# A change to a kernel

A Trainium2 kernel in Tile for eight cores. Each change is traced through the code before it is run; then its result is given, and at the end why.

## The inputs

From the reference program:

~~~python
kernel_name = 'mk_audio_tower_d1_tok_aud1d512_r4_1fe26c'
~~~

The reference program's inputs, by name, type and shape, before any split over the cores:

~~~text
x: bfloat16 [64, 5000]
L0_tok_weight: bfloat16 [16, 5000, 128]
L0_tok_bias: bfloat16 [16, 128]
L0_tok_mask: bfloat16 [5000, 128]
L0_attn_gamma: bfloat16 [128]
L0_attn_w_qkv: bfloat16 [128, 1536]
L0_attn_b_qkv: bfloat16 [1536]
L0_attn_w_a: bfloat16 [128, 512]
L0_attn_b_a: bfloat16 [512]
L0_attn_w_out: bfloat16 [512, 128]
L0_attn_b_out: bfloat16 [128]
L0_ffn_Ws: bfloat16 [128, 8]
L0_ffn_bs: bfloat16 [8]
L0_ffn_W1: bfloat16 [8, 128, 512]
L0_ffn_b1: bfloat16 [8, 512]
L0_ffn_W2: bfloat16 [8, 512, 128]
L0_ffn_b2: bfloat16 [8, 128]
~~~

## The kernel

This version passes the check below.

~~~python
import concourse.bass as bass
import concourse.tile as tile
from concourse import mybir
from concourse.masks import make_identity
BF = mybir.dt.bfloat16
F32 = mybir.dt.float32
U32 = mybir.dt.uint32
ALU = mybir.AluOpType
ACTF = mybir.ActivationFunctionType
PSUM = bass.MemoryType.PSUM
NOSYNC = mybir.DependencyClass.NoSync
ALL = [list(range(8))]
G8 = ("core_a", "core_b", "hbm")
CH = 5
NQ = 125
QA = 112
E = 16
B = 64
T = 128
GROUPS = (2, 2, 3, 3, 2, 1, 1, 1, 1)
BANKS = ((0, 8), (8, 14), (14, 16))
def input_shard_spec():
    return {
        "x": (None, G8),
        "L0_tok_weight": (None, G8, None),
        "L0_tok_mask": (G8, None),
    }
def after(tc, dma, inst, why, cls=mybir.DependencyClass.Sync):
    tc.add_manual_dep(dma.ins, inst.ins.name,
                      mybir.DependencyInfo(cls, mybir.DependencyReason.DATA), reason=why)
def kernel(tc, ins, outs):
    nc = tc.nc
    x, W, mask = ins["x"], ins["L0_tok_weight"], ins["L0_tok_mask"]
    out = outs[0]
    W1, W2 = ins["L0_ffn_W1"], ins["L0_ffn_W2"]
    flat = "p a b -> p (a b)"
    with tc.sbuf_pool(name="sb", bufs=1) as sb, tc.tile_pool(name="ps", bufs=1, space=PSUM) as ps:
        wz = sb.tile([128, 512], BF, name="wz")
        nc.vector.memset(wz[:], 0.0)
        nwarm = [0]
        def keep_warm(n, tag):
            if n:
                nwarm[0] += 1
                wp = ps.tile([128, 512], F32, name=f"wp{nwarm[0]}", tag=tag)
                for _ in range(n):
                    nc.tensor.matmul(wp[:], wz[:, :128], wz[:], start=True, stop=True)
        with tc.manual_schedule(engines={mybir.EngineType.PE, mybir.EngineType.DVE, mybir.EngineType.Activation, mybir.EngineType.SP}):
            wv = W[:, :, :].rearrange("e (q c) p -> q e (c p)", c=CH)
            mview = mask[:, :].rearrange("(q c) p -> q (c p)", c=CH)
            wt = sb.tile([128, E, CH * 128], BF, name="wt")
            mk = sb.tile([128, CH * 128], BF, name="mk")
            xs = sb.tile([B, NQ * CH], BF, name="xs")
            nc.scalar.dma_start(out=xs[:], in_=x[:, :])
            nc.sync.dma_start(out=mk[:QA], in_=mview[:QA])
            nc.scalar.dma_start(out=mk[QA:NQ], in_=mview[QA:])
            nc.sync.dma_start(out=wt[:QA, 0:2], in_=wv[:QA, 0:2])
            nc.scalar.dma_start(out=wt[QA:NQ, 0:4], in_=wv[QA:, 0:4])
            nc.sync.dma_start(out=wt[:QA, 2:4], in_=wv[:QA, 2:4])
            nc.scalar.dma_start(out=wt[QA:NQ, 4:], in_=wv[QA:, 4:])
            nc.scalar.preload_act_table_set("natural_log_exp_and_others")
            e0 = 0
            for n in GROUPS:
                if e0 >= 4:
                    nc.sync.dma_start(out=wt[:QA, e0:e0 + n], in_=wv[:QA, e0:e0 + n])
                e0 += n
            wa = sb.tile([128, 512], BF, name="wa")
            nc.sync.dma_start(out=wa[:], in_=ins["L0_attn_w_a"][:, :])
            wqkv = sb.tile([128, 1536], BF, name="wqkv")
            nc.sync.dma_start(out=wqkv[:], in_=ins["L0_attn_w_qkv"][:, :])
            ident = sb.tile([128, 128], BF, name="ident")
            make_identity(nc, ident[:])
            ones = sb.tile([1, 128], BF, name="ones")
            nc.vector.memset(ones[:], 1.0)
            sel = sb.tile([E, 8, E], BF, name="sel")
            nc.gpsimd.tensor_copy(out=sel[:], in_=ident[:E, :E].unsqueeze(1).to_broadcast([E, 8, E]))
            cen = sb.tile([128, 128], BF, name="cen")
            cen_i = nc.gpsimd.tensor_scalar(out=cen[:], in0=ident[:], scalar1=-1.0 / 128.0, scalar2=None, op0=ALU.add)
            tb = sb.tile([E, 128], BF, name="tb")
            after(tc, nc.gpsimd.dma_start(out=tb[:], in_=ins["L0_tok_bias"][:, :]), cen_i, 'issue order', NOSYNC)
            rows = sb.tile([1, 1536 + 512 + 128 + 8 + 128], BF, name="rows")
            off = {}
            o = 0
            for nm, n in (("L0_attn_b_qkv", 1536), ("L0_attn_b_a", 512), ("L0_attn_b_out", 128),
                          ("L0_ffn_bs", 8), ("L0_attn_gamma", 128)):
                after(tc, nc.gpsimd.dma_start(out=rows[:, o:o + n], in_=ins[nm][:].unsqueeze(0)), cen_i, 'issue order', NOSYNC)
                off[nm] = o
                o += n
            def row(nm, a, n):
                return rows[:, off[nm] + a:off[nm] + a + n]
            wsr = sb.tile([128, 8], BF, name="wsr")
            after(tc, nc.gpsimd.dma_start(out=wsr[:], in_=ins["L0_ffn_Ws"][:, :]), cen_i, 'issue order', NOSYNC)
            b1 = sb.tile([8, 512], BF, name="b1")
            after(tc, nc.gpsimd.dma_start(out=b1[:], in_=ins["L0_ffn_b1"][:, :]), cen_i, 'issue order', NOSYNC)
            b2 = sb.tile([8, 128], BF, name="b2")
            after(tc, nc.gpsimd.dma_start(out=b2[:], in_=ins["L0_ffn_b2"][:, :]), cen_i, 'issue order', NOSYNC)
            avg = sb.tile([128, 128], BF, name="avg")
            nc.vector.memset(avg[:], 1.0 / 128.0)
            tiny = sb.tile([128, 1], F32, name="tiny")
            nc.vector.memset(tiny[:], 1e-36)
            epsb = sb.tile([128, 1], F32, name="epsb")
            nc.vector.memset(epsb[:], 1e-5)
            tri = sb.tile([128, 8, 16], BF, name="tri")
            nc.vector.memset(tri[:], 1.0)
            nc.gpsimd.affine_select(out=tri[:], in_=tri[:], compare_op=ALU.is_ge, fill=0.0, base=0,
                                    pattern=[[16, 8], [1, 16]], channel_multiplier=-1)
            nc.gpsimd.affine_select(out=tri[:], in_=tri[:], compare_op=ALU.is_ge, fill=0.0, base=0,
                                    pattern=[[-16, 8], [0, 16]], channel_multiplier=1)
            cm = sb.tile([128, 64], BF, name="cm")
            trif = tri[:].rearrange(flat)
            for g in range(2):
                nc.gpsimd.tensor_copy(out=cm[g * 64:(g + 1) * 64], in_=trif[g * 64:(g + 1) * 64, g * 64:(g + 1) * 64])
            io8 = sb.tile([128, 8], F32, name="io8")
            nc.gpsimd.iota(io8[:], pattern=[[1, 8]], base=0, channel_multiplier=0,
                           allow_small_or_imprecise_dtypes=True)
            onesq = sb.tile([128, 128], BF, name="onesq")
            nc.vector.memset(onesq[:], 1.0)
            pk = sb.tile([8, 2], F32, name="pk")
            nc.gpsimd.tensor_tensor(out=pk[:], in0=ident[:8, 0:2], in1=ident[:8, 2:4], op=ALU.add)
            nc.gpsimd.tensor_tensor(out=pk[:], in0=pk[:], in1=ident[:8, 4:6], op=ALU.add)
            nc.gpsimd.tensor_tensor(out=pk[:], in0=pk[:], in1=ident[:8, 6:8], op=ALU.add)
            dia = sb.tile([128, 8, 128], BF, name="dia")
            for e in range(8):
                nc.scalar.activation(out=dia[:, e], in_=ident[:], func=ACTF.Copy, scale=float(e + 1), bias=-1.0)
            keep_warm(5, "b7")
            xtp = ps.tile([128, CH, B], BF, name="xtp", tag="b0")
            xv = xs[:].rearrange("b (q c) -> b c q", c=CH)
            for c in range(CH):
                nc.tensor.transpose(xtp[:NQ, c], xv[:, c], ident[:B, :B])
            xt = sb.tile([128, CH, B], BF, name="xt")
            nc.vector.tensor_copy(out=xt[:NQ], in_=xtp[:NQ])
            keep_warm(5, "b7")
            hp = [ps.tile([128, b - a, B], F32, name=f"hp{i}", tag=t)
                  for i, ((a, b), t) in enumerate(zip(BANKS, ("b1", "b2", "b3")))]
            mine = sb.tile([128, B, E], BF, name="mine")
            recv = sb.tile([128, 8 * T], BF, name="recv")
            e0 = 0
            bk = 0
            for gi, n in enumerate(GROUPS):
                wm = sb.tile([128, n, CH * 128], BF, name=f"wm{gi}")
                nc.vector.tensor_tensor(out=wm[:NQ], in0=wt[:NQ, e0:e0 + n],
                                        in1=mk[:NQ].unsqueeze(1).to_broadcast([NQ, n, CH * 128]), op=ALU.mult)
                for k in range(n):
                    e = e0 + k
                    a, b = BANKS[bk]
                    for c in range(CH):
                        nc.tensor.matmul(hp[bk][:, e - a], wm[:NQ, k, c * 128:(c + 1) * 128], xt[:NQ, c],
                                         start=(e == a and c == 0), stop=(e == b - 1 and c == CH - 1),
                                         skip_group_check=True)
                    if e == b - 1:
                        dst = mine[:, :, a:b].rearrange("p b e -> p e b")
                        if bk < 2:
                            nc.scalar.copy(out=dst, in_=hp[bk][:])
                        else:
                            nc.vector.tensor_copy(out=dst, in_=hp[bk][:])
                        bk += 1
                e0 += n
                keep_warm((1, 2, 2, 1, 0, 0, 0, 0, 0)[gi], "b7")
            with tc.collective(replica_groups=ALL, shared_outs=[recv[:]], sems=1) as cc:
                (rs,) = cc.sems
                inc = cc.remote_dma_broadcast_einops(recv[:], mine[:].rearrange("p b e -> p (b e)"), remote_sem=rs,
                                                     rearrange="R p (S t) -> S p (R t)")
                cc.wait_inc(rs, inc, acquire=[recv[:]])
            bt = sb.tile([128, 128], BF, name="bt")
            btp = ps.tile([128, 128], F32, name="btp", tag="b5")
            nc.tensor.matmul(btp[:], tb[:], sel[:].rearrange("k a b -> k (a b)"), start=True, stop=True)
            nc.scalar.copy(out=bt[:], in_=btp[:])
            gp = ps.tile([128, 17], F32, name="gp", tag="b0")
            nc.tensor.matmul(gp[:, 0:1], row("L0_attn_gamma", 0, 128), ones[:, :1], start=True, stop=False,
                             skip_group_check=True)
            nc.tensor.matmul(gp[:, 1:9], ones[:], row("L0_ffn_bs", 0, 8), start=False, stop=False, skip_group_check=True)
            nc.tensor.matmul(gp[:, 9:17], cen[:], wsr[:], start=False, stop=True, skip_group_check=True)
            gps = sb.tile([128, 17], F32, name="gps")
            nc.scalar.copy(out=gps[:], in_=gp[:, 0:17])
            gam = gps[:, 0:1]
            bsb = gps[:, 1:9]
            wsc = gps[:, 9:17]
            qp = ps.tile([128, 4, 128], F32, name="qp", tag="b3")
            kp = ps.tile([128, 4, 128], F32, name="kp", tag="b4")
            vp = ps.tile([128, 512], F32, name="vp", tag="b6")
            az = ps.tile([128, 512], F32, name="az", tag="b1")
            nc.tensor.matmul(vp[:], ones[:], row("L0_attn_b_qkv", 1024, 512), start=True, stop=False)
            for c in range(4):
                nc.tensor.matmul(kp[:, c], row("L0_attn_b_qkv", 512 + c * 128, 128), ones[:], start=(c == 0), stop=False,
                                 skip_group_check=True)
            nc.tensor.matmul(az[:], ones[:], row("L0_attn_b_a", 0, 512), start=True, stop=False)
            for c in range(4):
                nc.tensor.matmul(qp[:, c], row("L0_attn_b_qkv", c * 128, 128), ones[:], start=(c == 0), stop=False,
                                 skip_group_check=True)
            keep_warm(3, "b7")
            blocks = [bt[:]] + [recv[:, r * T:(r + 1) * T] for r in range(8)]
            hc = ps.tile([128, 128], F32, name="hc", tag="b5")
            for i, blk in enumerate(blocks):
                red = nc.tensor.matmul(hc[:], cen[:], blk, start=(i == 0), stop=(i == 8))
            sq = sb.tile([128, 128], BF, name="sq")
            nc.scalar.activation(out=sq[:], in_=hc[:], func=ACTF.Square)
            gh = sb.tile([128, 128], F32, name="gh")
            nc.vector.tensor_scalar(out=gh[:], in0=hc[:], scalar1=gam, scalar2=None, op0=ALU.mult)
            keep_warm(1, "b7")
            var = ps.tile([128, 128], F32, name="var", tag="b0")
            nc.tensor.matmul(var[:], avg[:], sq[:], start=True, stop=True)
            lv = sb.tile([128, 128], F32, name="lv")
            nc.scalar.activation(out=lv[:], in_=var[:], func=ACTF.Ln, bias=tiny[:])
            sbc = sb.tile([128, 128], F32, name="sbc")
            nc.scalar.activation(out=sbc[:], in_=lv[:], func=ACTF.Exp, scale=-0.5)
            xT = sb.tile([128, 128], BF, name="xT")
            nc.vector.scalar_tensor_tensor(out=xT[:], in0=sbc[:], scalar=(1e-5 * 1e-24 / 128.0) ** -0.5, in1=gh[:],
                                           op0=ALU.min, op1=ALU.mult)
            keep_warm(3, "b7")
            wo = sb.tile([128, 4, 128], BF, name="wo")
            after(tc, nc.sync.dma_start(out=wo[:], in_=ins["L0_attn_w_out"][:, :].rearrange("(c p) d -> p c d", p=128)),
                  red, "behind the exchange")
            w1 = sb.tile([128, 8, 512], BF, name="w1")
            w2 = sb.tile([128, 8, 4, 128], BF, name="w2")
            w1v = W1[:, :, :].rearrange("e d f -> d e f")
            w2v = W2[:, :, :].rearrange("e (p c) d -> p e c d", c=4)
            for i in range(2):
                after(tc, nc.sync.dma_start(out=w1[:, i * 4:(i + 1) * 4], in_=w1v[:, i * 4:(i + 1) * 4]),
                      red, "behind the exchange")
            for i in range(2):
                after(tc, nc.sync.dma_start(out=w2[:, i * 4:(i + 1) * 4], in_=w2v[:, i * 4:(i + 1) * 4]),
                      red, "behind the exchange")
            nc.tensor.matmul(az[:], xT[:], wa[:], start=False, stop=True)
            for c in range(4):
                nc.tensor.matmul(kp[:, c], wqkv[:, 512 + c * 128:512 + (c + 1) * 128], xT[:], start=False, stop=(c == 3),
                                 skip_group_check=True)
            for c in range(4):
                nc.tensor.matmul(qp[:, c], wqkv[:, c * 128:(c + 1) * 128], xT[:], start=False, stop=(c == 3),
                                 skip_group_check=True)
            u = sb.tile([128, 512], BF, name="u")
            uc = sb.tile([128, 512], BF, name="uc")
            la = sb.tile([128, 512], BF, name="la")
            L = [ps.tile([128, 2, 128], F32, name=f"L{i}", tag=("b2", "b5")[i]) for i in range(2)]
            qb = sb.tile([128, 4, 128], BF, name="qb")
            ac = sb.tile([128, 4, 128], BF, name="ac")
            ai = sb.tile([128, 4, 128], F32, name="ai")
            qs = sb.tile([128, 4, 128], BF, name="qs")
            ks = sb.tile([128, 4, 128], BF, name="ks")
            vs = sb.tile([128, 512], BF, name="vs")
            for i in range(2):
                f = slice(i * 256, (i + 1) * 256)
                nc.scalar.activation(out=u[:, f], in_=az[:, f], func=ACTF.Exp, scale=-1.0)
                nc.vector.tensor_scalar(out=uc[:, f], in0=u[:, f], scalar1=1e10 - 1.0, scalar2=None, op0=ALU.min)
            for i in range(2):
                f = slice(i * 256, (i + 1) * 256)
                nc.scalar.activation(out=la[:, f], in_=uc[:, f], func=ACTF.Ln, bias=1.0)
                for c in (2 * i, 2 * i + 1):
                    nc.tensor.matmul(L[i][:, c % 2], la[:, c * 128:(c + 1) * 128], trif, start=(c % 2 == 0),
                                     stop=(c % 2 == 1), skip_group_check=True)
            nc.vector.tensor_scalar(out=qb[:], in0=qp[:], scalar1=0.125, scalar2=None, op0=ALU.mult)
            nc.tensor.matmul(vp[:], xT[:], wqkv[:, 1024:1536], start=False, stop=True)
            h = ps.tile([128, 128], F32, name="h", tag="b7")
            hT = ps.tile([128, 128], F32, name="hT", tag="b0")
            for i, blk in enumerate(blocks):
                nc.tensor.matmul(h[:], blk, ident[:], start=(i == 0), stop=False, skip_group_check=True)
                nc.tensor.matmul(hT[:], ident[:], blk, start=(i == 0), stop=False, skip_group_check=True)
            nc.tensor.matmul(h[:], ones[:], row("L0_attn_b_out", 0, 128), start=False, stop=False, skip_group_check=True)
            nc.tensor.matmul(hT[:], row("L0_attn_b_out", 0, 128), ones[:], start=False, stop=False, skip_group_check=True)
            for i in range(2):
                s = slice(2 * i, 2 * i + 2)
                nc.scalar.activation(out=ai[:, s], in_=L[i][:], func=ACTF.Exp)
                nc.vector.scalar_tensor_tensor(out=ks[:, s], in0=ai[:, s], scalar=1e8, in1=kp[:, s],
                                               op0=ALU.min, op1=ALU.mult)
                nc.scalar.activation(out=ac[:, s], in_=L[i][:], func=ACTF.Exp, scale=-1.0)
                nc.vector.tensor_tensor(out=qs[:, s], in0=qb[:, s], in1=ac[:, s], op=ALU.mult)
            nc.scalar.copy(out=vs[:], in_=vp[:])
            cmv = cm[:].unsqueeze(1).to_broadcast([128, 4, 64])
            at = []
            for par in range(2):
                s = ps.tile([128, 4, 64], F32, name=f"s{par}", tag=("b1", "b2")[par])
                lo = par * 64
                for c in range(4):
                    for g in range(2):
                        tk = slice(g * 64, (g + 1) * 64)
                        nc.tensor.matmul(s[tk, c], ks[lo:lo + 64, c, tk], qs[lo:lo + 64, c, tk], start=True, stop=True)
                a = sb.tile([128, 4, 64], BF, name=f"at{par}")
                nc.vector.tensor_tensor(out=a[:], in0=s[:], in1=cmv, op=ALU.mult)
                at.append(a)
            keep_warm(1, "b6")
            os_ = sb.tile([128, 4, 128], BF, name="os_")
            for g in range(2):
                tk = slice(g * 64, (g + 1) * 64)
                op_ = ps.tile([128, 4, 64], F32, name=f"op{g}", tag=f"b{3 + g}")
                for c in range(4):
                    for par in range(2):
                        hd = 2 * c + par
                        nc.tensor.matmul(op_[par * 64:(par + 1) * 64, c], vs[tk, hd * 64:(hd + 1) * 64], at[par][tk, c],
                                         start=True, stop=True)
                if g == 0:
                    nc.scalar.copy(out=os_[:, :, tk], in_=op_[:])
                else:
                    nc.vector.tensor_copy(out=os_[:, :, tk], in_=op_[:])
            keep_warm(1, "b6")
            for c in range(4):
                nc.tensor.matmul(h[:], os_[:, c], wo[:, c], start=False, stop=(c == 3), skip_group_check=True)
            for c in range(4):
                nc.tensor.matmul(hT[:], wo[:, c], os_[:, c], start=False, stop=(c == 3), skip_group_check=True)
            st2 = sb.tile([128, 6], F32, name="st2")
            mv2 = sb.tile([128, 2], F32, name="mv2")
            nc.vector.bn_stats(out=st2[:], in_=h[:])
            nc.vector.bn_aggr(out=mv2[:], in_=st2[:])
            ln2 = sb.tile([128, 1], F32, name="ln2")
            rs2 = sb.tile([128, 1], F32, name="rs2")
            hh = sb.tile([128, 128], F32, name="hh")
            nc.scalar.copy(out=hh[:], in_=hT[:])
            nc.scalar.activation(out=ln2[:], in_=mv2[:, 1:2], func=ACTF.Ln, bias=epsb[:])
            nc.scalar.activation(out=rs2[:], in_=ln2[:], func=ACTF.Exp, scale=-0.5)
            rl = ps.tile([128, 8], F32, name="rl", tag="b5")
            nc.tensor.matmul(rl[:], hh[:], wsc, start=True, stop=True)
            keep_warm(2, "b6")
            lgs = sb.tile([128, 8], F32, name="lgs")
            nc.vector.scalar_tensor_tensor(out=lgs[:], in0=rl[:], scalar=rs2[:], in1=bsb, op0=ALU.mult, op1=ALU.add)
            m8 = sb.tile([128, 8], F32, name="m8")
            nc.vector.max(out=m8[:], in_=lgs[:])
            i8 = sb.tile([128, 8], U32, name="i8")
            nc.vector.max_index(out=i8[:], in_max=m8[:], in_values=lgs[:])
            idf = sb.tile([128, 1], F32, name="idf")
            nc.vector.tensor_copy(out=idf[:], in_=i8[:, 0:1])
            nmr = sb.tile([128, 1], F32, name="nmr")
            nc.gpsimd.tensor_scalar(out=nmr[:], in0=mv2[:, 0:1], scalar1=rs2[:], scalar2=-1.0, op0=ALU.mult, op1=ALU.mult)
            x2 = sb.tile([128, 128], BF, name="x2")
            nc.scalar.activation(out=x2[:], in_=h[:], func=ACTF.Identity, scale=rs2[:], bias=nmr[:])
            nc.scalar.preload_act_table(ACTF.Gelu)
            keep_warm(4, "b6")
            D = sb.tile([128, 8, 128], BF, name="D")
            xm = sb.tile([128, 8, 128], BF, name="xm")
            xmps = []
            for i in range(4):
                ee = slice(i * 2, (i + 1) * 2)
                nc.vector.tensor_scalar(out=D[:, ee], in0=dia[:, ee], scalar1=idf[:], scalar2=None, op0=ALU.is_equal)
                xmp = ps.tile([128, 256], F32, name=f"xmp{i}", tag=f"b{1 + i}")
                nc.tensor.matmul(xmp[:], x2[:], D[:, ee].rearrange(flat), start=True, stop=True)
                xmps.append(xmp)
            ohb = sb.tile([128, 8], BF, name="ohb")
            nc.gpsimd.tensor_scalar(out=ohb[:], in0=io8[:], scalar1=idf[:], scalar2=None, op0=ALU.is_equal)
            ohp = ps.tile([8, 128], BF, name="ohp", tag="b0")
            ohT = sb.tile([8, 128], BF, name="ohT")
            ohk = sb.tile([8, 2, 128], BF, name="ohk")
            obp = ps.tile([128, 4, 128], F32, name="obp", tag="b5")
            Dp = D[:].rearrange("p (q k) t -> p k q t", k=2)
            for k in range(2):
                nc.tensor.matmul(obp[:], onesq[:], Dp[:, k], start=(k == 0), stop=(k == 1))
            for i in (0, 1, 3, 2):
                ee = slice(i * 2, (i + 1) * 2)
                if i % 2 == 0:
                    nc.vector.tensor_copy(out=xm[:, ee].rearrange(flat), in_=xmps[i][:])
                else:
                    nc.scalar.copy(out=xm[:, ee].rearrange(flat), in_=xmps[i][:])
            nc.tensor.transpose(ohp[:], ohb[:], ident[:])
            nc.vector.tensor_copy(out=ohT[:], in_=ohp[:])
            for k in range(2):
                nc.vector.tensor_scalar(out=ohk[:, k], in0=ohT[:], scalar1=pk[:, k:k + 1], scalar2=None, op0=ALU.mult)
            obc = sb.tile([128, 4, 128], BF, name="obc")
            nc.scalar.copy(out=obc[:], in_=obp[:])
            zs = [ps.tile([128, 128], F32, name=f"z{c}", tag=f"b{(6, 0, 1, 2)[c]}") for c in range(4)]
            gts = []
            def up(c, es):
                for e in es:
                    nc.tensor.matmul(zs[c][:], w1[:, e, bass.ds(c, 128, step=4)], xm[:, e], start=(e == 0), stop=(e == 7),
                                     skip_group_check=True)
            for i in range(2):
                for c in range(4):
                    up(c, (2 * i, 2 * i + 1))
            for c in range(4):
                nc.tensor.matmul(zs[c][:], b1[:, bass.ds(c, 128, step=4)], ohT[:], start=False, stop=False,
                                 skip_group_check=True)
            y = ps.tile([128, 256], F32, name="y", tag="b3")
            for k in range(2):
                nc.tensor.matmul(y[:, k * 128:(k + 1) * 128], ohk[:, k], b2[:], start=(k == 0), stop=False,
                                 skip_group_check=True)
            sh = sb.tile([128, 8], F32, name="sh")
            nc.vector.tensor_scalar(out=sh[:], in0=lgs[:], scalar1=m8[:, 0:1], scalar2=None, op0=ALU.subtract)
            th = sb.tile([128, 8], F32, name="th")
            nc.scalar.activation(out=th[:], in_=sh[:], func=ACTF.Tanh, scale=0.5)
            den = sb.tile([128, 8], F32, name="den")
            nc.vector.tensor_scalar(out=den[:], in0=th[:], scalar1=-1.0, scalar2=1.0, op0=ALU.mult, op1=ALU.add)
            rden = sb.tile([128, 8], F32, name="rden")
            nc.vector.reciprocal(out=rden[:], in_=den[:])
            ex = sb.tile([128, 8], F32, name="ex")
            nc.vector.scalar_tensor_tensor(out=ex[:], in0=th[:], scalar=1.0, in1=rden[:], op0=ALU.add, op1=ALU.mult)
            ssum = sb.tile([128, 1], F32, name="ssum")
            nc.vector.tensor_reduce(out=ssum[:], in_=ex[:], axis=mybir.AxisListType.X, op=ALU.add)
            pm = sb.tile([128, 1], F32, name="pm")
            nc.vector.reciprocal(out=pm[:], in_=ssum[:])
            h2s = sb.tile([128, 128], F32, name="h2s")
            nc.scalar.copy(out=h2s[:], in_=h[:])
            pp = sb.tile([128, 2], F32, name="pp")
            ohv = ohb[:].rearrange("p (q k) -> p k q", k=2)
            nc.vector.tensor_reduce(out=pp[:], in_=ohv, axis=mybir.AxisListType.X, op=ALU.add)
            nc.vector.tensor_scalar(out=pp[:], in0=pp[:], scalar1=pm[:], scalar2=None, op0=ALU.mult)
            for c in range(4):
                up(c, range(4, 8))
                gt_ = sb.tile([128, 128], BF, name=f"g{c}")
                nc.scalar.activation(out=gt_[:], in_=zs[c][:], func=ACTF.Gelu)
                gm = sb.tile([128, 4, 128], BF, name=f"gm{c}")
                nc.vector.tensor_tensor(out=gm[:], in0=obc[:], in1=gt_[:].unsqueeze(1).to_broadcast([128, 4, 128]),
                                        op=ALU.mult)
                gts.append(gm)
            for c in range(4):
                for q in range(4):
                    nc.tensor.matmul(y[:], gts[c][:, q], w2[:, 2 * q:2 * q + 2, c], start=False, stop=(c == 3 and q == 3),
                                     skip_group_check=True)
            ya = sb.tile([128, 128], F32, name="ya")
            nc.vector.scalar_tensor_tensor(out=ya[:], in0=y[:, 0:128], scalar=pp[:, 0:1], in1=h2s[:], op0=ALU.mult, op1=ALU.add)
            fin = sb.tile([128, 128], BF, name="fin")
            nc.vector.scalar_tensor_tensor(out=fin[:], in0=y[:, 128:256], scalar=pp[:, 1:2], in1=ya[:], op0=ALU.mult, op1=ALU.add)
            allr = sb.tile([128, 8 * 128], BF, name="allr")
            with tc.collective(replica_groups=ALL, shared_outs=[allr[:]], sems=1) as cc:
                (rs,) = cc.sems
                inc = cc.remote_dma_broadcast_einops(allr[:], fin[:], remote_sem=rs,
                                                     repeat="R (a b) p -> S (R a) (b p)", sizes={"b": 8})
                cc.wait_inc(rs, inc, acquire=[allr[:]])
            nc.sync.dma_start(out=out[:, :, :].rearrange("b e p -> (b e p)").rearrange("(q f) -> q f", q=128), in_=allr[:])
~~~

## The check

Each version is built for the chip and then run in the instruction-level simulator with its race detector on. The run must end, and the outputs must be finite and agree with the reference within bounds. A version can fail by a data race, a semaphore race, a deadlock, NaN or inf, wrong values, a read of memory that it has not written, or a refusal by the build. The simulator fills memory that was never written with NaN and refuses most reads of bytes that still belong to an earlier tile. Tile gives a tile its slot at its first write; tiles of one tag take their slots in the order in which the code first writes them, while other ready work may be reordered; a deadlock over slots is found when the kernel is built.

## Change 1, to the kernel above

~~~diff
--- before.py
+++ after.py
@@ -89,10 +89,12 @@
                 return rows[:, off[nm] + a:off[nm] + a + n]
             wsr = sb.tile([128, 8], BF, name="wsr")
             after(tc, nc.gpsimd.dma_start(out=wsr[:], in_=ins["L0_ffn_Ws"][:, :]), cen_i, 'issue order', NOSYNC)
-            b1 = sb.tile([8, 512], BF, name="b1")
-            after(tc, nc.gpsimd.dma_start(out=b1[:], in_=ins["L0_ffn_b1"][:, :]), cen_i, 'issue order', NOSYNC)
-            b2 = sb.tile([8, 128], BF, name="b2")
-            after(tc, nc.gpsimd.dma_start(out=b2[:], in_=ins["L0_ffn_b2"][:, :]), cen_i, 'issue order', NOSYNC)
+            b1 = sb.tile([128, 512], BF, name="b1")
+            nc.vector.memset(b1[:], 0.0)
+            after(tc, nc.gpsimd.dma_start(out=b1[:8], in_=ins["L0_ffn_b1"][:, :]), cen_i, 'issue order', NOSYNC)
+            b2 = sb.tile([128, 128], BF, name="b2")
+            nc.vector.memset(b2[:], 0.0)
+            after(tc, nc.gpsimd.dma_start(out=b2[:8], in_=ins["L0_ffn_b2"][:, :]), cen_i, 'issue order', NOSYNC)
             avg = sb.tile([128, 128], BF, name="avg")
             nc.vector.memset(avg[:], 1.0 / 128.0)
             tiny = sb.tile([128, 1], F32, name="tiny")
@@ -109,6 +111,10 @@
             trif = tri[:].rearrange(flat)
             for g in range(2):
                 nc.gpsimd.tensor_copy(out=cm[g * 64:(g + 1) * 64], in_=trif[g * 64:(g + 1) * 64, g * 64:(g + 1) * 64])
+            ohT = sb.tile([128, 128], BF, name="ohT")
+            nc.vector.memset(ohT[:], 0.0)
+            ohk = sb.tile([128, 2, 128], BF, name="ohk")
+            nc.vector.memset(ohk[:], 0.0)
             io8 = sb.tile([128, 8], F32, name="io8")
             nc.gpsimd.iota(io8[:], pattern=[[1, 8]], base=0, channel_multiplier=0,
                            allow_small_or_imprecise_dtypes=True)
@@ -182,30 +188,38 @@
             for c in range(4):
                 nc.tensor.matmul(kp[:, c], row("L0_attn_b_qkv", 512 + c * 128, 128), ones[:], start=(c == 0), stop=False,
                                  skip_group_check=True)
-            nc.tensor.matmul(az[:], ones[:], row("L0_attn_b_a", 0, 512), start=True, stop=False)
+            nc.tensor.matmul(az[:], ones[:], row("L0_attn_b_a", 0, 512), start=True, stop=False, skip_group_check=True)
             for c in range(4):
                 nc.tensor.matmul(qp[:, c], row("L0_attn_b_qkv", c * 128, 128), ones[:], start=(c == 0), stop=False,
                                  skip_group_check=True)
-            keep_warm(3, "b7")
+            h = ps.tile([128, 128], F32, name="h", tag="b7")
+            hT = ps.tile([128, 128], F32, name="hT", tag="b0")
+            nc.tensor.matmul(h[:], ones[:], row("L0_attn_b_out", 0, 128), start=True, stop=False, skip_group_check=True)
+            nc.tensor.matmul(hT[:], row("L0_attn_b_out", 0, 128), ones[:], start=True, stop=False, skip_group_check=True)
+            keep_warm(3, "b2")
             blocks = [bt[:]] + [recv[:, r * T:(r + 1) * T] for r in range(8)]
-            hc = ps.tile([128, 128], F32, name="hc", tag="b5")
+            hv = ps.tile([128, 2, 128], F32, name="hv", tag="b5")
+            hc, var = hv[:, 0], hv[:, 1]
+            def residual(bs):
+                for i in bs:
+                    nc.tensor.matmul(h[:], blocks[i], ident[:], start=False, stop=False, skip_group_check=True)
+                    nc.tensor.matmul(hT[:], ident[:], blocks[i], start=False, stop=False, skip_group_check=True)
             for i, blk in enumerate(blocks):
-                red = nc.tensor.matmul(hc[:], cen[:], blk, start=(i == 0), stop=(i == 8))
+                red = nc.tensor.matmul(hc, cen[:], blk, start=(i == 0), stop=(i == 8))
             sq = sb.tile([128, 128], BF, name="sq")
-            nc.scalar.activation(out=sq[:], in_=hc[:], func=ACTF.Square)
+            nc.scalar.activation(out=sq[:], in_=hc, func=ACTF.Square)
             gh = sb.tile([128, 128], F32, name="gh")
-            nc.vector.tensor_scalar(out=gh[:], in0=hc[:], scalar1=gam, scalar2=None, op0=ALU.mult)
-            keep_warm(1, "b7")
-            var = ps.tile([128, 128], F32, name="var", tag="b0")
-            nc.tensor.matmul(var[:], avg[:], sq[:], start=True, stop=True)
+            nc.vector.tensor_scalar(out=gh[:], in0=hc, scalar1=gam, scalar2=None, op0=ALU.mult)
+            residual(range(0, 2))
+            nc.tensor.matmul(var, avg[:], sq[:], start=True, stop=True)
             lv = sb.tile([128, 128], F32, name="lv")
-            nc.scalar.activation(out=lv[:], in_=var[:], func=ACTF.Ln, bias=tiny[:])
+            nc.scalar.activation(out=lv[:], in_=var, func=ACTF.Ln, bias=tiny[:])
             sbc = sb.tile([128, 128], F32, name="sbc")
             nc.scalar.activation(out=sbc[:], in_=lv[:], func=ACTF.Exp, scale=-0.5)
             xT = sb.tile([128, 128], BF, name="xT")
             nc.vector.scalar_tensor_tensor(out=xT[:], in0=sbc[:], scalar=(1e-5 * 1e-24 / 128.0) ** -0.5, in1=gh[:],
                                            op0=ALU.min, op1=ALU.mult)
-            keep_warm(3, "b7")
+            residual(range(2, 9))
             wo = sb.tile([128, 4, 128], BF, name="wo")
             after(tc, nc.sync.dma_start(out=wo[:], in_=ins["L0_attn_w_out"][:, :].rearrange("(c p) d -> p c d", p=128)),
                   red, "behind the exchange")
@@ -219,7 +233,9 @@
             for i in range(2):
                 after(tc, nc.sync.dma_start(out=w2[:, i * 4:(i + 1) * 4], in_=w2v[:, i * 4:(i + 1) * 4]),
                       red, "behind the exchange")
-            nc.tensor.matmul(az[:], xT[:], wa[:], start=False, stop=True)
+            for i in range(2):
+                f = slice(i * 256, (i + 1) * 256)
+                nc.tensor.matmul(az[:, f], xT[:], wa[:, f], start=False, stop=True, skip_group_check=True)
             for c in range(4):
                 nc.tensor.matmul(kp[:, c], wqkv[:, 512 + c * 128:512 + (c + 1) * 128], xT[:], start=False, stop=(c == 3),
                                  skip_group_check=True)
@@ -248,13 +264,6 @@
                                      stop=(c % 2 == 1), skip_group_check=True)
             nc.vector.tensor_scalar(out=qb[:], in0=qp[:], scalar1=0.125, scalar2=None, op0=ALU.mult)
             nc.tensor.matmul(vp[:], xT[:], wqkv[:, 1024:1536], start=False, stop=True)
-            h = ps.tile([128, 128], F32, name="h", tag="b7")
-            hT = ps.tile([128, 128], F32, name="hT", tag="b0")
-            for i, blk in enumerate(blocks):
-                nc.tensor.matmul(h[:], blk, ident[:], start=(i == 0), stop=False, skip_group_check=True)
-                nc.tensor.matmul(hT[:], ident[:], blk, start=(i == 0), stop=False, skip_group_check=True)
-            nc.tensor.matmul(h[:], ones[:], row("L0_attn_b_out", 0, 128), start=False, stop=False, skip_group_check=True)
-            nc.tensor.matmul(hT[:], row("L0_attn_b_out", 0, 128), ones[:], start=False, stop=False, skip_group_check=True)
             for i in range(2):
                 s = slice(2 * i, 2 * i + 2)
                 nc.scalar.activation(out=ai[:, s], in_=L[i][:], func=ACTF.Exp)
@@ -263,18 +272,21 @@
                 nc.scalar.activation(out=ac[:, s], in_=L[i][:], func=ACTF.Exp, scale=-1.0)
                 nc.vector.tensor_tensor(out=qs[:, s], in0=qb[:, s], in1=ac[:, s], op=ALU.mult)
             nc.scalar.copy(out=vs[:], in_=vp[:])
-            cmv = cm[:].unsqueeze(1).to_broadcast([128, 4, 64])
-            at = []
-            for par in range(2):
-                s = ps.tile([128, 4, 64], F32, name=f"s{par}", tag=("b1", "b2")[par])
-                lo = par * 64
-                for c in range(4):
-                    for g in range(2):
-                        tk = slice(g * 64, (g + 1) * 64)
-                        nc.tensor.matmul(s[tk, c], ks[lo:lo + 64, c, tk], qs[lo:lo + 64, c, tk], start=True, stop=True)
-                a = sb.tile([128, 4, 64], BF, name=f"at{par}")
-                nc.vector.tensor_tensor(out=a[:], in0=s[:], in1=cmv, op=ALU.mult)
-                at.append(a)
+            cmv = cm[:].unsqueeze(1).to_broadcast([128, 2, 64])
+            keep_warm(2, "b5")
+            sc_ = [ps.tile([128, 4, 64], F32, name=f"s{par}", tag=("b1", "b2")[par]) for par in range(2)]
+            at = [sb.tile([128, 4, 64], BF, name=f"at{par}") for par in range(2)]
+            for i in range(2):
+                cc_ = slice(2 * i, 2 * i + 2)
+                for c in (2 * i, 2 * i + 1):
+                    for par in range(2):
+                        lo = par * 64
+                        for g in range(2):
+                            tk = slice(g * 64, (g + 1) * 64)
+                            nc.tensor.matmul(sc_[par][tk, c], ks[lo:lo + 64, c, tk], qs[lo:lo + 64, c, tk],
+                                             start=True, stop=True)
+                for par in range(2):
+                    nc.vector.tensor_tensor(out=at[par][:, cc_], in0=sc_[par][:, cc_], in1=cmv, op=ALU.mult)
             keep_warm(1, "b6")
             os_ = sb.tile([128, 4, 128], BF, name="os_")
             for g in range(2):
@@ -306,7 +318,6 @@
             nc.scalar.activation(out=rs2[:], in_=ln2[:], func=ACTF.Exp, scale=-0.5)
             rl = ps.tile([128, 8], F32, name="rl", tag="b5")
             nc.tensor.matmul(rl[:], hh[:], wsc, start=True, stop=True)
-            keep_warm(2, "b6")
             lgs = sb.tile([128, 8], F32, name="lgs")
             nc.vector.scalar_tensor_tensor(out=lgs[:], in0=rl[:], scalar=rs2[:], in1=bsb, op0=ALU.mult, op1=ALU.add)
             m8 = sb.tile([128, 8], F32, name="m8")
@@ -332,34 +343,34 @@
                 xmps.append(xmp)
             ohb = sb.tile([128, 8], BF, name="ohb")
             nc.gpsimd.tensor_scalar(out=ohb[:], in0=io8[:], scalar1=idf[:], scalar2=None, op0=ALU.is_equal)
-            ohp = ps.tile([8, 128], BF, name="ohp", tag="b0")
-            ohT = sb.tile([8, 128], BF, name="ohT")
-            ohk = sb.tile([8, 2, 128], BF, name="ohk")
-            obp = ps.tile([128, 4, 128], F32, name="obp", tag="b5")
-            Dp = D[:].rearrange("p (q k) t -> p k q t", k=2)
-            for k in range(2):
-                nc.tensor.matmul(obp[:], onesq[:], Dp[:, k], start=(k == 0), stop=(k == 1))
+            ohp = ps.tile([8, 128], BF, name="ohp", tag="b4")
             for i in (0, 1, 3, 2):
                 ee = slice(i * 2, (i + 1) * 2)
                 if i % 2 == 0:
                     nc.vector.tensor_copy(out=xm[:, ee].rearrange(flat), in_=xmps[i][:])
                 else:
                     nc.scalar.copy(out=xm[:, ee].rearrange(flat), in_=xmps[i][:])
-            nc.tensor.transpose(ohp[:], ohb[:], ident[:])
-            nc.vector.tensor_copy(out=ohT[:], in_=ohp[:])
-            for k in range(2):
-                nc.vector.tensor_scalar(out=ohk[:, k], in0=ohT[:], scalar1=pk[:, k:k + 1], scalar2=None, op0=ALU.mult)
-            obc = sb.tile([128, 4, 128], BF, name="obc")
-            nc.scalar.copy(out=obc[:], in_=obp[:])
             zs = [ps.tile([128, 128], F32, name=f"z{c}", tag=f"b{(6, 0, 1, 2)[c]}") for c in range(4)]
             gts = []
             def up(c, es):
                 for e in es:
                     nc.tensor.matmul(zs[c][:], w1[:, e, bass.ds(c, 128, step=4)], xm[:, e], start=(e == 0), stop=(e == 7),
                                      skip_group_check=True)
-            for i in range(2):
-                for c in range(4):
-                    up(c, (2 * i, 2 * i + 1))
+            for c in range(4):
+                up(c, (0, 1))
+            Dq = sb.tile([128, 4, 128], BF, name="Dq")
+            Dp = D[:].rearrange("p (q k) t -> p k q t", k=2)
+            nc.vector.tensor_tensor(out=Dq[:], in0=Dp[:, 0], in1=Dp[:, 1], op=ALU.add)
+            obp = ps.tile([128, 4, 128], F32, name="obp", tag="b5")
+            nc.tensor.transpose(ohp[:], ohb[:], ident[:])
+            nc.vector.tensor_copy(out=ohT[:8], in_=ohp[:])
+            for k in range(2):
+                nc.vector.tensor_scalar(out=ohk[:8, k], in0=ohT[:8], scalar1=pk[:, k:k + 1], scalar2=None, op0=ALU.mult)
+            for c in range(4):
+                up(c, (2, 3))
+            nc.tensor.matmul(obp[:], onesq[:], Dq[:].rearrange(flat), start=True, stop=True)
+            obc = sb.tile([128, 4, 128], BF, name="obc")
+            nc.scalar.copy(out=obc[:], in_=obp[:])
             for c in range(4):
                 nc.tensor.matmul(zs[c][:], b1[:, bass.ds(c, 128, step=4)], ohT[:], start=False, stop=False,
                                  skip_group_check=True)
~~~

### Trace

1. The diff, in order.
- `b1`, `b2` grow to 128 partitions, with a DVE memset before a DMA into `[:8]`.
- `ohT`, `ohk` move up, grow to 128 partitions and are memset.
- The `az` bias matmul gains `skip_group_check`; `h` (b7) and `hT` (b0) open early with their bias rows; one `keep_warm` moves to b2.
- `hc` and `var` become halves of `hv` (b5); `residual` adds the blocks; two b7 `keep_warm` calls go.
- `az` is finished in two column halves.
- The old `h`/`hT` loop is removed.
- Scores are computed by c-pair into `sc_` (b1, b2), after `keep_warm(2, "b5")`.
- One b6 `keep_warm` is removed.
- `ohp` moves to b4; `Dq` is new; `obp` takes one matmul; the tail is reordered.

2. Padded operands. The z bias matmul reads `b1[:, bass.ds(c, 128, step=4)]` and `ohT[:]` with K=128. Who writes rows 8..127? `nc.vector.memset(b1[:], 0.0)` and `nc.vector.memset(ohT[:], 0.0)`; rows 0..7 come later from the DMA and from `tensor_copy(out=ohT[:8], in_=ohp[:])`. `ohk` and `b2` follow the same form. Zero times zero adds nothing, so the sums keep their values. The memset and the DMA overlap in bytes, so Tile orders the DMA after the memset. The NOSYNC edge to `cen_i` adds no loop, since the memset waits on nothing that these DMAs produce.

3. SBUF space. A tile of 8 partitions already reserved its bytes on all 128, so the only growth is `Dq`, 4·128·2 = 1024 bytes. Large tiles such as `wt` (20480), the `wm` tiles (20480 together), `w1` and `w2` (8192 each) leave the total far below the limit.

4. Slots of b7 and b0. b7 runs through the early `keep_warm` tiles, the last at gi=3, then `h`. No later line takes b7. b0 runs xtp, gp, hT, z1. The first write of `hT` needs gp released, which `nc.scalar.copy(out=gps[:], in_=gp[:, 0:17])` gives; ACT has it ahead of anything that depends on hT. z1 needs `hh` copied from hT; that copy stands well before. The old `var` and `ohp` tenants of b0 are gone.

5. Slots of b2 and b5. b2: hp1, the warm tile, L0, s1, xmp1, z3. hp1 is drained by an ACT copy in the group loop. b5: btp, hv, L1, the warm tile, rl, obp. The b5 warm tile waits for both exps of `L[1]`, which ACT reaches without needing the warm matmuls. Could PE be stuck there? The exps need `la`, earlier on ACT, and the L matmuls, earlier on PE. No cycle is found.

6. Accumulation into `h` and `hT`. The bias row has `start=True`; `residual(range(0, 2))` covers blocks 0 and 1, `residual(range(2, 9))` covers 2 to 8: nine blocks, each once, all `start=False`. The projection ends with `stop=(c == 3)`. Nothing else writes b7 or b0 meanwhile, so no other start flag clears their bits. The result is the former sum in another order.

7. `hc` and `var` in one bank. Does the start flag of `var` damage hc? It clears bits over the bank, not data, and hc is complete at i=8. Does PE write var while DVE reads hc for `gh`? `var` needs `sq`, which orders ACT, but not DVE by itself. Both are in the one tensor `hv`, and Tile serialises any same-bank pair of two engines within a tensor, so var also waits for `gh`, written earlier in program order. `lv` then reads a finished half.

8. `az` halves. The bias fills all 512 columns with start; the halves then add onto set bits. The exp of half 0 comes after both matmuls in the program, and the same bank tracking makes it wait for both. The removed full-width matmul had the same product.

9. Scores. First trip i=0: c=0,1, with par 0 in `sc_[0]` (b1) and par 1 in `sc_[1]` (b2). Then DVE reads columns 0:2 of each. Trip i=1 writes c=2,3 into those banks; the tracker orders these writes after the DVE reads. Interleaving par alternates row tiles 0 and 64. The Trainium skill's PSUM page says different row tiles must not write one bank together; here each row tile keeps its own bank, and g only changes the column tile, which may share a bank. Each matmul starts and stops, so clearing bits costs no data. `cmv` is [128,2,64], matching `at[par][:, cc_]`. All of `at` is written before the op matmuls.

10. `Dq` and `obp`. `D[:, e]` is 1 on the diagonal where `idf` equals e, else 0; the two k halves never both hold 1, so the bf16 add is exact. Is a 3-D output [128,4,128] legal with a 2-D moving operand of 512? The y matmul already pairs a 2-D `y[:]` with a 3-D `w2[:, 2 * q:2 * q + 2, c]`, showing that element counts rather than ranks must agree; here both are 512, one bank. Both DVE inputs start at partition 0.

11. Tail order. PE: `up(c, (0, 1))`, transpose, `up(c, (2, 3))`, obp, bias. z2 and z3 need xmp0 and xmp1 copied; b4 for ohp needs xmp3 copied by ACT. DVE: xm 0, xm 2, Dq, then the ohT copy, which waits for the transpose; the transpose waits for Pool's `ohb` and earlier PE work that uses only xm 0 and released slots. ACT: xm 1, xm 3, then obc, which waits for obp, itself behind `up(c, (2, 3))` needing xm 1. Every wait points backwards. Each z starts at e=0 and stops at e=7, with the bias between.

12. Names. `hc`, `var`, `s`, `a` have no later reader under an old meaning; `blocks` is defined before `residual` is called. The collectives and their semaphores are untouched.

13. Weighing. No fault follows from the lines. The riskiest new access is the PE write of `var` beside the DVE read of `hc` in one bank; the single tensor `hv`, `hc, var = hv[:, 0], hv[:, 1]`, closes it through bank-level ordering. A smaller doubt is the builder's view of the 3-D/2-D pair in obp. The version is expected to pass.

Verdict before the run: it passes the check (chance of passing: 88 in 100).

### Result

The version passed the check.

## Why change 1 passed

A near version deadlocked:

~~~text
concourse.bass_interp.DeadlockException: Deadlock detected!
Tile ohp_555 (needed by I-575, InstMatmult from kernel.py::365) is waiting for a slot of tag 'b0' of pool 'ps' (bufs=1); all of that tag's slots are held by z1_561.
If the tiles on a line above must be live at the same time, raise bufs= for their tag or give some of them another tag.
Core 0, ins I-576, InstTensorCopy from kernel.py::366 deadlocked waiting for instruction I-575, InstMatmult from kernel.py::365 to complete in instruction I-576
Core 0, ins I-577, InstTensorScalarPtr from kernel.py::368 deadlocked waiting for instruction I-576, InstTensorCopy from kernel.py::366 to complete in instruction I-577
[cut]
~~~

From that version to this one:

~~~diff
--- before.py
+++ after.py
@@ -344,5 +344,5 @@
             ohb = sb.tile([128, 8], BF, name="ohb")
             nc.gpsimd.tensor_scalar(out=ohb[:], in0=io8[:], scalar1=idf[:], scalar2=None, op0=ALU.is_equal)
-            ohp = ps.tile([8, 128], BF, name="ohp", tag="b0")
+            ohp = ps.tile([8, 128], BF, name="ohp", tag="b4")
             for i in (0, 1, 3, 2):
                 ee = slice(i * 2, (i + 1) * 2)
~~~

The riskiest place is the reordered tail. There `for c in range(4): up(c, (0, 1))` now stands before `nc.tensor.transpose(ohp[:], ohb[:], ident[:])`, so z1, whose tag is b0 in `(6, 0, 1, 2)[c]`, gets its slot before ohp is first written.

`ohp = ps.tile([8, 128], BF, name="ohp", tag="b4")` keeps this right. The previous tenant of b4 is xmp3, which is released by the ACT copy into xm. That copy does not depend on the transpose.

The near version differs only in `tag="b0"`, and its message says ohp waits for b0, held by z1. z1 cannot be released: its bias matmul reads `ohT[:]`, and `nc.vector.tensor_copy(out=ohT[:8], in_=ohp[:])` needs the transpose that is waiting. z1's last matmuls stand later still. The cycle is therefore transpose, z1's release, z1's bias matmul, ohT, transpose.

The deciding rule is that a tag with `bufs=1` serves its tiles in the order of first write, and a slot returns only after its tile's last use. The check's text gives the order, and the message names the holder.

In the kernel before the change ohp also had b0. There the transpose stood before every `up`, so ohp was first and z1 waited for its copy.

On a chip. No chip run of this version is shown, and a pass in the simulator leaves that open.

The trace in hindsight. The forecast was right. Step 11 decided it: it put the transpose behind `up(c, (0, 1))` and found that "b4 for ohp needs xmp3 copied by ACT". Step 4 listed b0 as xtp, gp, hT, z1, without ohp. 

Step 13 picked the write of `var` beside the read of `hc` as the riskiest access, whereas the near run shows how close the tag of ohp was. The pass settles for the simulator the open doubt over obp's 3-D output with a flat operand, and shows no race on `hv`.

To carry over. When the first write of a PSUM tile is moved behind another tile's first write, list the tenants of its tag in the new write order, and check that no earlier tenant's last use depends on the moved tile.
